# A change to a kernel

A Trainium2 kernel in Tile. Each change is traced through the code before it is run; then its result is given, and at the end why.

## The inputs

From the reference program:

~~~python
kernel_name = 'mk_adaln_ffn_d2_seqx_r8_8a9123'
~~~

The reference program's inputs, by name, type and shape:

~~~text
x: float32 [128, 32, 256]
itok_B_0_6: int32 [128]
itok_B_1_198: int32 [128]
L0_cond_W: float32 [256, 256]
L0_cond_A: float32 [8, 16, 256]
L0_cond_Bm: float32 [8, 256, 16]
L0_cond_scalings: float32 [8]
L0_ffn_gate_w: float32 [8, 256]
L0_ffn_w1: float32 [8, 128, 256]
L0_ffn_w2: float32 [8, 256, 128]
L0_ffn_w3: float32 [8, 128, 256]
L0_ffn_ws1: float32 [128, 256]
L0_ffn_ws2: float32 [256, 128]
L0_ffn_ws3: float32 [128, 256]
L1_cond_weights: float32 [200, 32, 32]
L1_ffn_w_up: float32 [512, 256]
L1_ffn_w_down: float32 [256, 512]
~~~

## The kernel

This version passes the check below. Parts that the changes do not touch are left out, as marked.

~~~python
from contextlib import ExitStack
import concourse.bass as bass
import concourse.tile as tile
from concourse import mybir
from concourse._compat import with_exitstack
F32 = mybir.dt.float32
BF16 = mybir.dt.bfloat16
I32 = mybir.dt.int32
AF = mybir.ActivationFunctionType
ALU = mybir.AluOpType
AX = mybir.AxisListType
P = 128
D = 256
B, T = 128, 32
NT = B * T // P
GT = 4
NG = NT // GT
GB = GT * P // T
E = 8
FF = 512
# ... lines 21 to 27 stand in the diff
    tc: tile.TileContext,
    x: bass.AP,
    idx0: bass.AP,
    idx1: bass.AP,
    W: bass.AP,
    A: bass.AP,
    Bm: bass.AP,
    scal: bass.AP,
    gate_w: bass.AP,
    w1: bass.AP,
    w2: bass.AP,
    w3: bass.AP,
    ws1: bass.AP,
    ws2: bass.AP,
    ws3: bass.AP,
    cw: bass.AP,
    w_up: bass.AP,
    w_down: bass.AP,
    consts: bass.AP,
    out: bass.AP,
):
    nc = tc.nc
    PSUM = bass.MemoryType.PSUM
    xt = x.rearrange("b t d -> (b t) d").rearrange("(g n p) d -> g p n d", p=P, n=GT)
    ot = out.rearrange("b t d -> (b t) d").rearrange("(g n p) d -> g p n d", p=P, n=2)
    cpool = ctx.enter_context(tc.tile_pool(name="cpool", bufs=1))
    small = ctx.enter_context(tc.tile_pool(name="small", bufs=3))
    turn = [0]
    def evac(dst, src):
        turn[0] += 1
        if turn[0] % 2:
            nc.vector.tensor_copy(dst, src)
        else:
            nc.scalar.copy(dst, src)
    cst = cpool.tile([P, NCONST], F32, name="cst")
    nc.sync.dma_start(cst, consts)
    ident = cst[:, C_ID : C_ID + P]
    had = cst[:, C_H : C_H + P]
# ... lines 66 to 72 stand in the diff
    dnT = cpool.tile([P, 4, D], BF16, name="dnT")
# ... lines 74 to 92 stand in the diff
            gn = stage.tile([E, D], F32, name="gn")
            i0 = stage.tile([P, B], I32, name="i0")
            i1 = stage.tile([P, B], I32, name="i1")
            sb = stage.tile([P, E], F32, name="sb")
            w1n = stage.tile([P, E, D], F32, name="w1n")
            w3n = stage.tile([P, E, D], F32, name="w3n")
            w2n = stage.tile([P, E, 2, P], F32, name="w2n")
            ws1n = stage.tile([P, D], F32, name="ws1n")
            ws3n = stage.tile([P, D], F32, name="ws3n")
# ... lines 102 to 123 stand in the diff
            nc.scalar.dma_start(w1n, w1.rearrange("e h d -> h e d"))
            nc.scalar.dma_start(w3n, w3.rearrange("e h d -> h e d"))
# ... lines 126 to 151 stand in the diff
            nc.vector.tensor_tensor(stmp, sb, cst[:, C_E16 : C_E16 + E], ALU.mult)
            nc.vector.tensor_reduce(scol, stmp, AX.X, ALU.add)
            nc.vector.tensor_scalar(
                mask, i0, cst[:, C_N16 : C_N16 + 1], scol, ALU.is_equal, ALU.mult
# ... lines 156 to 164 stand in the diff
                for c in range(2):
                    nc.tensor.transpose(
                        pt[:, k * D + c * P : k * D + (c + 1) * P],
# ... lines 168 to 174 stand in the diff
                    pt[:, k * P : (k + 1) * P], an[:, k * P : (k + 1) * P], ident
                )
                nc.tensor.transpose(
                    pt[:, D + k * P : D + (k + 1) * P],
                    bn[:, k].rearrange("p n r -> p (n r)"),
# ... lines 180 to 192 stand in the diff
                    pt = bank(ps_t, "t", f"pt_x{g}_{k}")
                    for n in range(GT):
                        nc.tensor.transpose(
                            pt[:, n * P : (n + 1) * P],
# ... lines 197 to 206 stand in the diff
                nc.vector.tensor_tensor(
                    xa.rearrange("p (b t) -> p b t", t=T),
                    pa.rearrange("p (b t) -> p b t", t=T),
# ... lines 210 to 245 stand in the diff
                sj = s.unsqueeze(2).to_broadcast([P, GT, E, E])
                se = s.unsqueeze(3).to_broadcast([P, GT, E, E])
                gt = small.tile([P, GT, E, E], F32, tag="gt", name=f"gt{g}")
                eq = small.tile([P, GT, E, E], F32, tag="eq", name=f"eq{g}")
                nc.vector.tensor_tensor(gt, sj, se, ALU.is_gt)
                nc.vector.tensor_tensor(eq, sj, se, ALU.is_equal)
                eqf = eq.rearrange("p n e j -> p n (e j)")
                nc.vector.tensor_tensor(
                    eqf,
                    eqf,
                    tri.rearrange("p e j -> p (e j)").unsqueeze(1).to_broadcast([P, GT, E * E]),
                    ALU.mult,
                )
# ... lines 259 to 284 stand in the diff
                    for i, src in enumerate((ws1n, ws3n)):
                        nc.tensor.transpose(
                            pt[:, k * D + i * P : k * D + (i + 1) * P],
# ... lines 288 to 298 stand in the diff
                flat = [upn.rearrange("p j d -> p (j d)"), dnn.rearrange("p j d -> p (j d)")]
                for i in range(2):
                    nc.vector.tensor_reduce(
                        part[:, i],
                        flat[i].rearrange("p (a b) -> p a b", a=16),
                        AX.X,
                        ALU.add,
                        apply_absolute_value=True,
                    )
                nc.vector.tensor_reduce(rs, part, AX.X, ALU.add)
                pw = ps_l.tile([P, 2], F32, tag="l", name="pw")
                nc.tensor.matmul(pw, ones, rs, start=True, stop=True)
                wscale = stage.tile([P, 2], F32, name="wscale")
                wrec = stage.tile([P, 2], F32, name="wrec")
                nc.vector.tensor_scalar(wscale, pw, 1.0 / (FF * D), EPS, ALU.mult, ALU.max)
                nc.vector.reciprocal(wrec, wscale)
                nc.vector.tensor_scalar(kq, wscale, 1.0 / QB, None, ALU.mult)
                for i in range(2):
                    nc.vector.tensor_scalar(
                        flat[i], flat[i], wrec[:, i : i + 1], 1.0, ALU.mult, ALU.min
                    )
                    nc.vector.tensor_scalar(flat[i], flat[i], -1.0, MAGIC, ALU.max, ALU.add)
                for k in range(2):
                    pt = bank(ps_t, "t", f"pt_up{k}")
                    for j in range(4):
                        nc.tensor.transpose(
                            pt[:, j * P : (j + 1) * P], upn[:, j, k * P : (k + 1) * P], ident
                        )
                    nc.vector.tensor_scalar(upT[:, k], pt, -MAGIC, None, ALU.add)
                for h in range(2):
                    pt = bank(ps_t, "t", f"pt_dn{h}")
                    for i in range(2):
                        f = 2 * h + i
                        for j in range(2):
                            nc.tensor.transpose(
                                pt[:, i * D + j * P : i * D + (j + 1) * P],
                                dnn[:, j, f * P : (f + 1) * P],
                                ident,
                            )
                    nc.vector.tensor_scalar(
                        dnT[:, 2 * h : 2 * h + 2].rearrange("p f d -> p (f d)"),
                        pt,
                        -MAGIC,
# ... lines 342 to 437 stand in the diff
    ps_q = ctx.enter_context(tc.tile_pool(name="ps_q", bufs=2, space=PSUM))
    ps_u = ctx.enter_context(tc.tile_pool(name="ps_u", bufs=2, space=PSUM))
    ps_r = ctx.enter_context(tc.tile_pool(name="ps_r", bufs=2, space=PSUM))
    TG = 2 * P
    def x_of(n):
        return xg[n // GT][:, n % GT]
    def clip_round(v):
        nc.vector.tensor_scalar(v, v, MAGIC + QB, MAGIC - QB, ALU.min, ALU.max)
    def condition(g):
        pa = ps_a.tile([P, 2, TG], F32, tag="a", name=f"py{g}")
        for i in range(2):
            n = 2 * g + i
            for k in range(2):
                nc.tensor.matmul(
                    pa[:, k, i * P : (i + 1) * P],
                    x_of(n)[:, k * P : (k + 1) * P],
                    bd[:, n],
                    start=True,
                    stop=True,
                )
        yT = work.tile([P, 2, TG], F32, tag="yT", name=f"yT{g}")
        nc.scalar.copy(yT, pa)
        return yT
    def quantize1(g, yT):
        pf = ps_a.tile([P, 2, D], F32, tag="a", name=f"pf{g}")
# ... lines 463 to 471 left out
        m = small.tile([P, 2], F32, tag="m", name=f"m{g}")
        sc = small.tile([P, 2], F32, tag="sc", name=f"sc{g}")
        s1 = small.tile([P, 2], F32, tag="s1", name=f"s1_{g}")
        s2 = small.tile([P, 2], F32, tag="s2", name=f"s2_{g}", bufs=6)
        nc.vector.tensor_reduce(m, pf, AX.X, ALU.max, apply_absolute_value=True)
        nc.vector.tensor_scalar(m, m, EPS, None, ALU.max)
        nc.vector.reciprocal(sc, m)
        nc.vector.tensor_scalar(sc, sc, QB, None, ALU.mult)
        nc.vector.tensor_scalar(s1, m, kq[:, 0:1], None, ALU.mult)
        nc.vector.scalar_tensor_tensor(s2, s1, FF**-0.5, s1, ALU.mult, ALU.mult)
        q1 = work.tile([P, 2, D], F32, tag="q1", name=f"q1_{g}")
        for i in range(2):
            nc.scalar.activation(
                q1[:, i], pf[:, i], AF.Identity, bias=magic, scale=sc[:, i : i + 1]
# ... lines 486 to 488 left out
    def up(g, q1):
        pq = ps_q.tile([P, 2, TG], F32, tag="q", name=f"pq{g}")
        for k in range(2):
            for i in range(2):
                nc.tensor.transpose(
                    pq[:, k, i * P : (i + 1) * P], q1[:, i, k * P : (k + 1) * P], ident
                )
        qT = work.tile([P, 2, TG], BF16, tag="qT", name=f"qT{g}")
        nc.vector.tensor_scalar(qT, pq, -MAGIC, None, ALU.add)
        r = work.tile([P, 4, TG], F32, tag="r", name=f"r{g}")
        for h in range(2):
            pu = ps_u.tile([P, 2, TG], F32, tag="u", name=f"pu{g}_{h}")
# ... lines 501 to 512 left out
        a = work.tile([P, 4, TG], F32, tag="a4", name=f"a{g}")
        b = work.tile([P, 4, TG], F32, tag="b4", name=f"b{g}")
        rv = r.rearrange("p (s v) t -> p s v t", v=2)
        av = a.rearrange("p (s v) t -> p s v t", v=2)
        nc.gpsimd.tensor_tensor(av[:, :, 0], rv[:, :, 0], rv[:, :, 1], ALU.add)
        nc.gpsimd.tensor_tensor(av[:, :, 1], rv[:, :, 0], rv[:, :, 1], ALU.subtract)
        nc.vector.tensor_tensor(b[:, 0:2], a[:, 0:2], a[:, 2:4], ALU.add)
        nc.vector.tensor_tensor(b[:, 2:4], a[:, 0:2], a[:, 2:4], ALU.subtract)
        return b
    def quantize2(g, b, s2):
        q2 = work.tile([P, 2, FF], F32, tag="q2", name=f"q2_{g}")
        dq = small.tile([P, 2], F32, tag="dq", name=f"dq{g}")
        for i in range(2):
            pr = ps_r.tile([P, FF], F32, tag="r", name=f"pr{g}_{i}")
# ... lines 527 to 534 left out
            m = small.tile([P, 1], F32, tag="m2", name=f"m2_{g}_{i}")
            sc = small.tile([P, 1], F32, tag="sc2", name=f"sc2_{g}_{i}")
            s2i = s2[:, i : i + 1]
            nc.vector.tensor_reduce(m, pr, AX.X, ALU.max, apply_absolute_value=True)
            nc.vector.tensor_scalar(m, m, s2i, EPS, ALU.mult, ALU.max)
            nc.vector.reciprocal(sc, m)
            nc.vector.tensor_scalar(sc, sc, s2i, QB, ALU.mult, ALU.mult)
            nc.vector.tensor_scalar(dq[:, i : i + 1], m, kq[:, 1:2], None, ALU.mult)
            nc.scalar.activation(q2[:, i], pr, AF.Identity, bias=magic, scale=sc)
        clip_round(q2)
        return q2, dq
    def down2(g, q2, dq):
        pd = ps_a.tile([P, 2, D], F32, tag="a", name=f"pd{g}")
        o = work.tile([P, 2, D], F32, tag="o", name=f"o{g}")
        for i in range(2):
            pq = ps_q.tile([P, 4, P], F32, tag="q", name=f"pq2_{g}_{i}")
            for f in range(4):
                nc.tensor.transpose(pq[:, f], q2[:, i, f * P : (f + 1) * P], ident)
            qT = work.tile([P, 4, P], BF16, tag="qT2", name=f"qT2_{g}_{i}")
            nc.scalar.activation(qT, pq, AF.Copy, bias=-MAGIC)
            for f in range(4):
                nc.tensor.matmul(pd[:, i], qT[:, f], dnT[:, f], start=(f == 0), stop=(f == 3))
        for i in range(2):
            nc.vector.scalar_tensor_tensor(
                o[:, i], pd[:, i], dq[:, i : i + 1], x_of(2 * g + i), ALU.mult, ALU.add
# ... lines 560 to 563 left out
    for s in range(G3 + 4):
        if s >= 4:
            down2(s - 4, *q2.pop(s - 4))
        if 3 <= s < G3 + 3:
            q2[s - 3] = quantize2(s - 3, b4.pop(s - 3), s2s.pop(s - 3))
        if 2 <= s < G3 + 2:
            b4[s - 2] = up(s - 2, q1.pop(s - 2))
        if 1 <= s < G3 + 1:
            q1[s - 1], s2s[s - 1] = quantize1(s - 1, y.pop(s - 1))
# ... lines 573 to 588 left out
    "L0_ffn_ws3",
    "L1_cond_weights",
    "L1_ffn_w_up",
    "L1_ffn_w_down",
]
def _constants():
    import numpy as np
    h = np.ones((1, 1), np.float32)
    while h.shape[0] < P:
        h = np.block([[h, h], [h, -h]])
    c = np.zeros((P, NCONST), np.float32)
    p = np.arange(P)
    e = np.arange(E)
    c[:, C_ID : C_ID + P] = np.eye(P)
    c[:, C_H : C_H + P] = h
    c[:, C_HS : C_HS + 3 * P] = np.concatenate([h, h, -h], axis=1) / 16.0
    c[:, C_TRI : C_TRI + E * E] = (e[None, :] < e[:, None]).reshape(1, -1)
# ... lines 606 to 611 stand in the diff
    import concourse.bacc as bacc
    from concourse.bass_utils import run_bass_kernel_spmd
    nc = bacc.Bacc("TRN2", target_bir_lowering=False, num_devices=1)
    arrays, args = {}, []
    for name in _INS + ["consts"]:
        a = np.ascontiguousarray(_constants() if name == "consts" else inputs[name])
        arrays[f"in_{name}"] = a
        args.append(
            nc.dram_tensor(f"in_{name}", a.shape, mybir.dt.from_np(a.dtype), kind="ExternalInput").ap()
        )
    args.append(nc.dram_tensor("out_0", (B, T, D), F32, kind="ExternalOutput").ap())
    with tile.TileContext(nc) as tc:
        tile_kernel(tc, *args)
    r = run_bass_kernel_spmd(nc, [arrays], core_ids=[0])
    return r.results[0]["out_0"]
~~~

## The check

Each version is built for the chip and then run in the instruction-level simulator with its race detector on. The run must end, and the outputs must be finite and agree with the reference within bounds. A version can fail by a data race, a semaphore race, a deadlock, NaN or inf, wrong values, a read of memory that it has not written, or a refusal by the build. The simulator fills memory that was never written with NaN and refuses most reads of bytes that still belong to an earlier tile. Tile gives a tile its slot at its first write; tiles of one tag take their slots in the order in which the code first writes them, while other ready work may be reordered; a deadlock over slots is found when the kernel is built. The race detector takes semaphore waits and drains, with what follows from them, as order. Queue order serves between TensorE's matmuls and transposes, except in the row-tile case below; on another engine it does not order a compute instruction's write after an earlier compute instruction's read, whatever the distance. It also counts as data races, when nothing orders them, two engines on one PSUM bank and 32-partition quadrant, reads included; two matmuls from different row tiles of one tiling mode into one bank and quadrant; and two Pool instructions in which different Q7 cores both read or both write the same 16 partitions, the cores being counted from each operand's start partition. A wait on an engine's compute instruction covers its earlier compute instructions. Most reads of SBUF or PSUM bytes last written under another tensor's name are refused, padding included.

## Change 1, to the kernel above

~~~diff
--- before.py
+++ after.py
@@ -21,7 +21,12 @@
 EPS = 1e-5
 QB = 127.0
 MAGIC = 12582912.0
-C_ID, C_H, C_HS, C_TRI, C_E16, C_N16, C_C32, NCONST = 0, 128, 256, 640, 704, 712, 713, 714
+NSLOT = 72
+REG = B * T
+ROW = D + E
+WCOL = 3 * D
+C_ID, C_H, C_HS, C_TRI, C_E16, C_N16, C_C32 = 0, 128, 256, 640, 704, 712, 713
+C_U, C_EREG, C_EW, C_EI, C_I, NCONST = 714, 842, 850, 858, 866, 866 + NSLOT
 @with_exitstack
 def tile_kernel(
     ctx: ExitStack,
@@ -66,7 +71,6 @@
     had256 = [cst[:, C_HS : C_HS + D], cst[:, C_HS + P : C_HS + P + D]]
     tri = cst[:, C_TRI : C_TRI + 64].rearrange("p (e j) -> p e j", j=E)
     xg = [cpool.tile([P, GT, D], F32, name=f"x{g}") for g in range(NG)]
-    comb = [cpool.tile([P, GT, E], F32, name=f"comb{g}") for g in range(NG)]
     bd = cpool.tile([P, NT, P], F32, name="bd")
     wg = cpool.tile([P, NT, T], F32, name="wg")
     upT = cpool.tile([P, 2, FF], BF16, name="upT")
@@ -74,19 +78,31 @@
     ones = cpool.tile([P, P], F32, name="ones")
     magic = cpool.tile([P, 1], F32, name="magic")
     kq = cpool.tile([P, 2], F32, name="kq")
+    dest = cpool.tile([P, NG, 2, GT], I32, name="dest")
+    slot = cpool.tile([P, NG, 2, GT], I32, name="slot")
     nc.gpsimd.memset(ones, 1.0)
     nc.gpsimd.memset(magic, MAGIC)
+    dram = ctx.enter_context(tc.tile_pool(name="dram", bufs=1, space=bass.MemoryType.DRAM))
+    xs = dram.tile([E * REG, ROW], F32, name="xs")
+    ys = dram.tile([NSLOT * P, D], F32, name="ys")
     with tc.tile_pool(name="moe", bufs=1) as moe:
-        hT = [moe.tile([P, 2, GT * P], F32, name=f"hT{g}") for g in range(NG)]
-        w13T = [moe.tile([P, 2, 512], F32, name=f"w13T{j}") for j in range(4)]
-        w13T.append(moe.tile([P, 2, 256], F32, name="w13Ts"))
-        w2T = [moe.tile([P, 2, D], F32, name=f"w2T{j}") for j in range(4)]
-        w2T.append(moe.tile([P, 1, D], F32, name="w2Ts"))
+        hc = [moe.tile([P, GT, ROW], F32, name=f"hc{g}") for g in range(NG)]
+        wall = moe.tile([P, E * WCOL], F32, name="wall")
+        wv = wall.rearrange("p (e w) -> p e w", w=WCOL)
+        ws13 = moe.tile([P, 2, 2, P], F32, name="ws13")
+        ws2T = moe.tile([P, D], F32, name="ws2T")
+        cum = moe.tile([P, NG + 1, E], BF16, name="cum")
+        onb = moe.tile([P, P], BF16, name="onb")
+        upper = moe.tile([P, P], BF16, name="upper")
+        oh = moe.tile([P, NSLOT, E], F32, name="oh")
+        tab = moe.tile([P, 2, NSLOT], I32, name="tab")
         with tc.tile_pool(name="stage", bufs=1) as stage, tc.tile_pool(
             name="work1", bufs=2
-        ) as work, tc.tile_pool(name="ps_t", bufs=3, space=PSUM) as ps_t, tc.tile_pool(
-            name="ps_m", bufs=3, space=PSUM
-        ) as ps_m, tc.tile_pool(name="ps_l", bufs=2, space=PSUM) as ps_l:
+        ) as work, tc.tile_pool(name="ps_t", bufs=2, space=PSUM) as ps_t, tc.tile_pool(
+            name="ps_a", bufs=1, space=PSUM
+        ) as ps_a, tc.tile_pool(name="ps_m", bufs=4, space=PSUM) as ps_m, tc.tile_pool(
+            name="ps_l", bufs=1, space=PSUM
+        ) as ps_l:
             wn = stage.tile([P, 2, D], F32, name="wn")
             an = stage.tile([P, D], F32, name="an")
             bn = stage.tile([P, 2, E, 16], F32, name="bn")
@@ -102,22 +118,22 @@
             ws2n = stage.tile([P, 2, P], F32, name="ws2n")
             upn = stage.tile([P, 4, D], F32, name="upn")
             dnn = stage.tile([P, 2, FF], F32, name="dnn")
+            nc.scalar.dma_start(wn, W.rearrange("(c p) d -> p c d", p=P))
             nc.sync.dma_start(xg[0], xt[0])
-            nc.scalar.dma_start(wn, W.rearrange("(c p) d -> p c d", p=P))
-            nc.scalar.dma_start(an, A.rearrange("n r d -> (n r) d"))
             for c in range(2):
                 nc.scalar.dma_start(
                     bn[:, c], Bm[:, c * P : (c + 1) * P, :].rearrange("n p r -> p n r")
                 )
             nc.scalar.dma_start(gn, gate_w)
+            nc.sync.dma_start(an, A.rearrange("n r d -> (n r) d"))
             nc.gpsimd.dma_start(
                 i0, idx0.rearrange("(o b) -> o b", o=1).partition_broadcast(P)
             )
             nc.gpsimd.dma_start(
-                i1, idx1.rearrange("(o b) -> o b", o=1).partition_broadcast(P)
+                sb, scal.rearrange("(o e) -> o e", o=1).partition_broadcast(P)
             )
             nc.gpsimd.dma_start(
-                sb, scal.rearrange("(o e) -> o e", o=1).partition_broadcast(P)
+                i1, idx1.rearrange("(o b) -> o b", o=1).partition_broadcast(P)
             )
             for g in range(1, NG):
                 nc.sync.dma_start(xg[g], xt[g])
@@ -126,26 +142,13 @@
             nc.scalar.dma_start(ws1n, ws1)
             nc.scalar.dma_start(ws3n, ws3)
             nc.scalar.dma_start(ws2n, ws2.rearrange("(c p) h -> p c h", p=P))
+            for e in range(E):
+                nc.sync.dma_start(w2n[:, e], w2[e].rearrange("(c p) h -> p c h", p=P))
             nc.sync.dma_start(upn, w_up.rearrange("(j p) d -> p j d", p=P))
             nc.sync.dma_start(dnn, w_down.rearrange("(j p) f -> p j f", p=P))
-            for e in range(E):
-                nc.sync.dma_start(w2n[:, e], w2[e].rearrange("(c p) h -> p c h", p=P))
-            off = stage.tile([P, NT], I32, name="off")
-            i1v = i1.rearrange("p (g q) -> p q g", q=4)
-            for q in range(4):
-                s = slice(32 * q, 32 * q + 32)
-                nc.vector.tensor_scalar(
-                    off[s, :], i1v[s, q, :], 32.0, cst[s, C_C32 : C_C32 + 1], ALU.mult, ALU.add
-                )
-            cw_rows = cw.rearrange("s c d -> (s c) d")
-            nc.gpsimd.memset(bd, 0.0)
-            for n in range(NT):
-                nc.gpsimd.indirect_dma_start(
-                    out=wg[:, n, :],
-                    out_offset=None,
-                    in_=cw_rows,
-                    in_offset=bass.IndirectOffsetOnAxis(ap=off[:, n : n + 1], axis=0),
-                )
+            nc.gpsimd.memset(onb, 1.0)
+            nc.gpsimd.memset(cum[:, 0], 0.0)
+            nc.vector.tensor_copy(upper, cst[:, C_U : C_U + P])
             scol = stage.tile([P, 1], F32, name="scol")
             stmp = stage.tile([P, E], F32, name="stmp")
             mask = stage.tile([P, B], F32, name="mask")
@@ -156,9 +159,9 @@
             )
             def bank(pool, tag, name):
                 return pool.tile([P, 512], F32, tag=tag, name=name)
-            WT = stage.tile([P, 2, D], F32, name="WT")
+            WT = stage.tile([P, 2, ROW], F32, name="WT")
             AT = stage.tile([P, 2, P], F32, name="AT")
-            BT = stage.tile([P, D], F32, name="BT")
+            BT = stage.tile([P, ROW], F32, name="BT")
             GW = stage.tile([P, 2, E], F32, name="GW")
             pt = bank(ps_t, "t", "pt_w")
             for k in range(2):
@@ -168,7 +171,7 @@
                         wn[:, c, k * P : (k + 1) * P],
                         ident,
                     )
-            evac(WT.rearrange("p k o -> p (k o)"), pt)
+            evac(WT[:, :, :D], pt.rearrange("p (k o) -> p k o", k=2))
             pt = bank(ps_t, "t", "pt_ab")
             for k in range(2):
                 nc.tensor.transpose(
@@ -180,13 +183,27 @@
                     ident,
                 )
             evac(AT.rearrange("p k o -> p (k o)"), pt[:, :D])
-            evac(BT, pt[:, D:])
+            evac(BT[:, :D], pt[:, D:])
             pt = bank(ps_t, "t", "pt_g")
             for k in range(2):
                 nc.tensor.transpose(
                     pt[:, k * E : (k + 1) * E], gn[:, k * P : (k + 1) * P], ident[:E, :E]
                 )
             evac(GW.rearrange("p k o -> p (k o)"), pt[:, : 2 * E])
+            pt = bank(ps_t, "t", "pt_gw")
+            for k in range(3):
+                for c in range(2):
+                    nc.tensor.matmul(
+                        pt[:, k * E : (k + 1) * E],
+                        wn[:, c, k * P : (k + 1) * P]
+                        if k < 2
+                        else bn[:, c].rearrange("p n r -> p (n r)"),
+                        GW[:, c],
+                        start=(c == 0),
+                        stop=(c == 1),
+                    )
+            evac(WT[:, :, D:], pt[:, : 2 * E].rearrange("p (k e) -> p k e", k=2))
+            evac(BT[:, D:], pt[:, 2 * E : 3 * E])
             def transpose_x(g):
                 xT = work.tile([P, 2, GT * P], F32, tag="xT", name=f"xT{g}")
                 for k in range(2):
@@ -197,10 +214,10 @@
                             xg[g][:, n, k * P : (k + 1) * P],
                             ident,
                         )
-                    evac(xT[:, k], pt)
+                    nc.scalar.copy(xT[:, k], pt)
                 return xT
             def project(g, xT):
-                pa = bank(ps_m, "m", f"pa{g}")
+                pa = bank(ps_a, "a", f"pa{g}")
                 for k in range(2):
                     nc.tensor.matmul(pa, AT[:, k], xT[:, k], start=(k == 0), stop=(k == 1))
                 xa = work.tile([P, GT * P], F32, tag="xa", name=f"xa{g}")
@@ -210,36 +227,19 @@
                     mask[:, g * GB : (g + 1) * GB].unsqueeze(2).to_broadcast([P, GB, T]),
                     ALU.mult,
                 )
-                phs = []
-                for c in range(2):
-                    ph = bank(ps_m, "m", f"ph{g}_{c}")
+                for n in range(GT):
+                    cols = slice(n * P, (n + 1) * P)
+                    ph = ps_m.tile([P, ROW], F32, tag="m", name=f"ph{g}_{n}")
                     for k in range(2):
                         nc.tensor.matmul(
-                            ph,
-                            WT[:, k, c * P : (c + 1) * P],
-                            xT[:, k],
-                            start=(k == 0),
-                            stop=False,
-                        )
-                    phs.append(ph)
-                for c, ph in enumerate(phs):
-                    nc.tensor.matmul(
-                        ph, BT[:, c * P : (c + 1) * P], xa, start=False, stop=True
-                    )
-                    evac(hT[g][:, c], ph)
+                            ph, xT[:, k, cols], WT[:, k], start=(k == 0), stop=False
+                        )
+                    nc.tensor.matmul(ph, xa[:, cols], BT, start=False, stop=True)
+                    nc.scalar.copy(hc[g][:, n], ph)
             def route(g):
-                pl = ps_l.tile([P, GT, E], F32, tag="l", name=f"pl{g}")
-                for n in range(GT):
-                    for k in range(2):
-                        nc.tensor.matmul(
-                            pl[:, n],
-                            hT[g][:, k, n * P : (n + 1) * P],
-                            GW[:, k],
-                            start=(k == 0),
-                            stop=(k == 1),
-                        )
+                lg = hc[g][:, :, D:]
                 s = small.tile([P, GT, E], F32, tag="s", name=f"s{g}")
-                nc.vector.tensor_scalar(s, pl, -88.0, None, ALU.max)
+                nc.vector.tensor_scalar(s, lg, -88.0, None, ALU.max)
                 nc.scalar.activation(s, s, AF.Exp, scale=-1.0)
                 nc.vector.tensor_scalar(s, s, 1.0, None, ALU.add)
                 nc.vector.reciprocal(s, s)
@@ -259,26 +259,71 @@
                 nc.vector.tensor_tensor(gt, gt, eq, ALU.add)
                 rank = small.tile([P, GT, E], F32, tag="rank", name=f"rank{g}")
                 nc.vector.tensor_reduce(rank, gt, AX.X, ALU.add)
-                nc.vector.scalar_tensor_tensor(comb[g], rank, 2.0, s, ALU.is_lt, ALU.mult)
-            def expert_weights(j):
+                chosen = small.tile([P, GT, E], BF16, tag="ch", name=f"chosen{g}")
+                nc.vector.tensor_scalar(chosen, rank, 2.0, None, ALU.is_lt)
+                nc.vector.scalar_tensor_tensor(lg, rank, 2.0, s, ALU.is_lt, ALU.mult)
+                before = small.tile([P, GT, E], BF16, tag="before", name=f"before{g}")
+                nc.vector.tensor_copy(before[:, 0], cum[:, g])
+                for n in range(1, GT):
+                    nc.vector.tensor_tensor(
+                        before[:, n], before[:, n - 1], chosen[:, n - 1], ALU.add
+                    )
+                nc.vector.tensor_tensor(
+                    cum[:, g + 1], before[:, GT - 1], chosen[:, GT - 1], ALU.add
+                )
+                pp = ps_l.tile([P, GT, E], F32, tag="l", name=f"pp{g}")
+                nc.tensor.matmul(pp, upper, chosen, start=True, stop=False)
+                nc.tensor.matmul(pp, onb, before, start=False, stop=True)
+                row = small.tile([P, GT, E], F32, tag="row", name=f"row{g}")
+                nc.vector.tensor_tensor(
+                    row,
+                    pp,
+                    cst[:, C_EREG : C_EREG + E].unsqueeze(1).to_broadcast([P, GT, E]),
+                    ALU.add,
+                )
+                pick = small.tile([P, 2, GT, E], F32, tag="pick", name=f"pick{g}")
+                for i in range(2):
+                    nc.vector.scalar_tensor_tensor(
+                        pick[:, i], rank, float(i), row, ALU.is_equal, ALU.mult
+                    )
+                df = small.tile([P, 2, GT], F32, tag="df", name=f"df{g}")
+                nc.vector.tensor_reduce(df, pick, AX.X, ALU.add)
+                nc.vector.tensor_copy(dest[:, g], df)
+                for n in range(GT):
+                    for i in range(2):
+                        ins = nc.gpsimd.indirect_dma_start(
+                            out=xs,
+                            out_offset=bass.IndirectOffsetOnAxis(
+                                ap=dest[:, g, i, n : n + 1], axis=0
+                            ),
+                            in_=hc[g][:, n],
+                            in_offset=None,
+                        ).ins
+                        tc.declare_no_dep(ins, group="xs", reason="every pair has its own row")
+                        tc.add_to_no_dep_group("xs", ins)
+            def expert_weights(e):
+                pt = bank(ps_t, "t", f"pt_13_{e}")
                 for k in range(2):
-                    pt = bank(ps_t, "t", f"pt_13_{j}_{k}")
-                    for i, (src, e) in enumerate(
-                        ((w1n, 2 * j), (w1n, 2 * j + 1), (w3n, 2 * j), (w3n, 2 * j + 1))
-                    ):
+                    for i, src in enumerate((w1n, w3n)):
                         nc.tensor.transpose(
-                            pt[:, i * P : (i + 1) * P], src[:, e, k * P : (k + 1) * P], ident
-                        )
-                    evac(w13T[j][:, k], pt)
-                pt = bank(ps_t, "t", f"pt_2_{j}")
-                for i in range(2):
-                    for c in range(2):
-                        nc.tensor.transpose(
-                            pt[:, i * D + c * P : i * D + (c + 1) * P],
-                            w2n[:, 2 * j + i, c],
+                            pt[:, k * D + i * P : k * D + (i + 1) * P],
+                            src[:, e, k * P : (k + 1) * P],
                             ident,
                         )
-                evac(w2T[j].rearrange("p e d -> p (e d)"), pt)
+                evac(wv[:, e, : 2 * D], pt)
+                if e % 2:
+                    pt = bank(ps_t, "t", f"pt_2_{e}")
+                    for i in range(2):
+                        for c in range(2):
+                            nc.tensor.transpose(
+                                pt[:, i * D + c * P : i * D + (c + 1) * P],
+                                w2n[:, e - 1 + i, c],
+                                ident,
+                            )
+                    evac(
+                        wv[:, e - 1 : e + 1, 2 * D :],
+                        pt.rearrange("p (i d) -> p i d", i=2),
+                    )
             def shared_weights():
                 pt = bank(ps_t, "t", "pt_s13")
                 for k in range(2):
@@ -288,11 +333,11 @@
                             src[:, k * P : (k + 1) * P],
                             ident,
                         )
-                evac(w13T[4].rearrange("p k f -> p (k f)"), pt)
+                evac(ws13.rearrange("p k i f -> p (k i f)"), pt)
                 pt = bank(ps_t, "t", "pt_s2")
                 for c in range(2):
                     nc.tensor.transpose(pt[:, c * P : (c + 1) * P], ws2n[:, c], ident)
-                evac(w2T[4][:, 0], pt[:, :D])
+                evac(ws2T, pt[:, :D])
             def ternary_weights():
                 rs = stage.tile([P, 2], F32, name="rs")
                 part = stage.tile([P, 2, 16], F32, name="part")
@@ -342,96 +387,260 @@
                         None,
                         ALU.add,
                     )
-            def block_diagonal():
+            def conditions():
+                off = stage.tile([P, NT], I32, name="off")
+                i1v = i1.rearrange("p (g q) -> p q g", q=4)
+                for q in range(4):
+                    s = slice(32 * q, 32 * q + 32)
+                    nc.vector.tensor_scalar(
+                        off[s, :],
+                        i1v[s, q, :],
+                        32.0,
+                        cst[s, C_C32 : C_C32 + 1],
+                        ALU.mult,
+                        ALU.add,
+                    )
+                cw_rows = cw.rearrange("s c d -> (s c) d")
+                nc.gpsimd.memset(bd, 0.0)
+                for n in range(NT):
+                    nc.gpsimd.indirect_dma_start(
+                        out=wg[:, n, :],
+                        out_offset=None,
+                        in_=cw_rows,
+                        in_offset=bass.IndirectOffsetOnAxis(ap=off[:, n : n + 1], axis=0),
+                    )
                 for q in range(4):
                     s = slice(32 * q, 32 * q + 32)
                     nc.gpsimd.tensor_copy(bd[s, :, s], wg[s, :, :])
+            def slot_table():
+                pc = ps_l.tile([P, E], F32, tag="l", name="pc")
+                nc.tensor.matmul(pc, onb, cum[:, NG], start=True, stop=True)
+                nt = stage.tile([P, E], F32, name="nt")
+                nc.vector.tensor_scalar(nt, pc, 1.0 / P, 127.0 / 256, ALU.mult, ALU.add)
+                nc.vector.tensor_scalar(nt, nt, MAGIC, -MAGIC, ALU.add, ALU.add)
+                st = stage.tile([P, E, E], F32, name="st")
+                first = stage.tile([P, E], F32, name="first")
+                last = stage.tile([P, E], F32, name="last")
+                nc.vector.tensor_tensor(
+                    st, tri, nt.unsqueeze(1).to_broadcast([P, E, E]), ALU.mult
+                )
+                nc.vector.tensor_reduce(first, st, AX.X, ALU.add)
+                nc.vector.tensor_tensor(last, first, nt, ALU.add)
+                it = cst[:, C_I : C_I + NSLOT].unsqueeze(2).to_broadcast([P, NSLOT, E])
+                ended = stage.tile([P, NSLOT, E], F32, name="ended")
+                nc.vector.tensor_tensor(
+                    oh, it, first.unsqueeze(1).to_broadcast([P, NSLOT, E]), ALU.is_ge
+                )
+                nc.vector.tensor_tensor(
+                    ended, it, last.unsqueeze(1).to_broadcast([P, NSLOT, E]), ALU.is_ge
+                )
+                nc.vector.tensor_tensor(oh, oh, ended, ALU.subtract)
+                base = stage.tile([P, E], F32, name="base")
+                nc.vector.scalar_tensor_tensor(
+                    base, first, -float(P), cst[:, C_EREG : C_EREG + E], ALU.mult, ALU.add
+                )
+                sums = stage.tile([P, 2, NSLOT], F32, name="sums")
+                for i, v in enumerate((cst[:, C_EW : C_EW + E], base)):
+                    nc.vector.tensor_tensor(
+                        ended, oh, v.unsqueeze(1).to_broadcast([P, NSLOT, E]), ALU.mult
+                    )
+                    nc.vector.tensor_reduce(sums[:, i], ended, AX.X, ALU.add)
+                nc.vector.tensor_copy(tab[:, 0], sums[:, 0])
+                nc.vector.scalar_tensor_tensor(
+                    tab[:, 1], cst[:, C_I : C_I + NSLOT], float(P), sums[:, 1], ALU.mult, ALU.add
+                )
+                return first
+            def slots_of_tokens(first):
+                nd = NG * 2 * GT
+                d = dest.rearrange("p g i n -> p (g i n)")
+                e32 = stage.tile([P, nd], I32, name="e32")
+                q32 = stage.tile([P, nd], I32, name="q32")
+                eh = stage.tile([P, nd, E], F32, name="eh")
+                ef = stage.tile([P, nd], F32, name="ef")
+                qf = stage.tile([P, nd], F32, name="qf")
+                nc.vector.tensor_single_scalar(e32, d, 12, ALU.logical_shift_right)
+                nc.vector.tensor_single_scalar(q32, d, REG - 1, ALU.bitwise_and)
+                nc.vector.tensor_copy(ef, e32)
+                nc.vector.tensor_copy(qf, q32)
+                nc.vector.tensor_tensor(
+                    eh,
+                    ef.unsqueeze(2).to_broadcast([P, nd, E]),
+                    cst[:, C_EI : C_EI + E].unsqueeze(1).to_broadcast([P, nd, E]),
+                    ALU.is_equal,
+                )
+                nc.vector.tensor_tensor(
+                    eh, eh, first.unsqueeze(1).to_broadcast([P, nd, E]), ALU.mult
+                )
+                nc.vector.tensor_reduce(ef, eh, AX.X, ALU.add)
+                nc.vector.scalar_tensor_tensor(
+                    slot.rearrange("p g i n -> p (g i n)"), ef, float(P), qf, ALU.mult, ALU.add
+                )
             xT = transpose_x(0)
             for g in range(NG):
                 nxt = transpose_x(g + 1) if g + 1 < NG else None
                 project(g, xT)
+                if g > 0:
+                    route(g - 1)
                 if 2 <= g < 6:
-                    expert_weights(g - 2)
+                    expert_weights(2 * g - 4)
+                    expert_weights(2 * g - 3)
                 elif g == 6:
                     shared_weights()
                 elif g == 7:
                     ternary_weights()
-                if g > 0:
-                    route(g - 1)
                 xT = nxt
             route(NG - 1)
-            block_diagonal()
+            first = slot_table()
+            slots_of_tokens(first)
+            conditions()
         with tc.tile_pool(name="work2", bufs=3) as work, tc.tile_pool(
-            name="ps_g", bufs=3, space=PSUM
-        ) as ps_g, tc.tile_pool(name="ps_h", bufs=3, space=PSUM) as ps_h, tc.tile_pool(
-            name="ps_o", bufs=2, space=PSUM
-        ) as ps_o:
-            outs = {}
-            def gate_up(n, j):
-                g, t = divmod(n, GT)
-                ne = 2 if j < 4 else 1
-                w = ne * P
-                pg = ps_g.tile([P, 512], F32, tag="g", name=f"pg{n}_{j}")
+            name="ps_t", bufs=2, space=PSUM
+        ) as ps_t, tc.tile_pool(name="ps_g", bufs=3, space=PSUM) as ps_g, tc.tile_pool(
+            name="ps_h", bufs=1, space=PSUM
+        ) as ps_h, tc.tile_pool(name="ps_o", bufs=2, space=PSUM) as ps_o:
+            def shared_up(g):
+                hT = work.tile([P, 2, GT * P], F32, tag="hT", name=f"hT{g}", bufs=2)
                 for k in range(2):
+                    pt = ps_t.tile([P, 512], F32, tag="t", name=f"pt_h{g}_{k}")
+                    for n in range(GT):
+                        nc.tensor.transpose(
+                            pt[:, n * P : (n + 1) * P],
+                            hc[g][:, n, k * P : (k + 1) * P],
+                            ident,
+                        )
+                    evac(hT[:, k], pt)
+                pgs = []
+                for i in range(2):
+                    pg = ps_g.tile([P, 512], F32, tag="g", name=f"pgs{g}_{i}")
+                    for k in range(2):
+                        nc.tensor.matmul(
+                            pg, ws13[:, k, i], hT[:, k], start=(k == 0), stop=(k == 1)
+                        )
+                    pgs.append(pg)
+                sil = work.tile([P, 512], F32, tag="sils", name=f"sils{g}", bufs=2)
+                hid = work.tile([P, 512], F32, tag="hids", name=f"hids{g}", bufs=2)
+                nc.scalar.activation(sil, pgs[0], AF.Silu)
+                nc.vector.tensor_tensor(hid, pgs[1], sil, ALU.mult)
+                return hid
+            def shared_down(g, hid):
+                for h in range(2):
+                    po = ps_o.tile([P, 2, D], F32, tag="o", name=f"pos{g}_{h}")
+                    for i in range(2):
+                        n = 2 * h + i
+                        nc.tensor.matmul(
+                            po[:, i], hid[:, n * P : (n + 1) * P], ws2T, start=True, stop=True
+                        )
+                    v = xg[g][:, 2 * h : 2 * h + 2]
+                    nc.vector.tensor_tensor(v, po, v, ALU.add)
+            regs = {}
+            why = "a sum over a one-hot row: one of eight columns, or one of 256 starts of tiles"
+            def reg(engine, which, j, most):
+                key = (engine, j // 16)
+                if key not in regs:
+                    lo = 16 * (j // 16)
+                    regs[key] = nc.values_load_multi_w_load_instructions(
+                        tab[0:1, which, lo : min(lo + 16, NSLOT)],
+                        engines=[engine],
+                        min_val=0,
+                        max_val=most,
+                        skip_runtime_bounds_check_because=why,
+                    )[1]
+                return regs[key][j % 16]
+            xts = {}
+            def fetch(u):
+                xin = work.tile([P, 2, ROW], F32, tag="xin", name=f"xin{u}", bufs=6)
+                for i in range(2):
+                    r = reg(mybir.EngineType.SP, 1, 2 * u + i, (E * REG) - P)
+                    nc.sync.dma_start(xin[:, i], xs[bass.ds(r, P), :])
+                xts[u] = xin
+            def turn_rows(u):
+                xin = xts[u]
+                pt = ps_t.tile([P, 2, 2, P], F32, tag="t", name=f"pt_s{u}")
+                for i in range(2):
+                    for k in range(2):
+                        nc.tensor.transpose(
+                            pt[:, i, k], xin[:, i, k * P : (k + 1) * P], ident
+                        )
+                xT = work.tile([P, 2, 2, P], F32, tag="xTs", name=f"xTs{u}")
+                evac(xT, pt)
+                cm = small.tile([P, 2, E], F32, tag="cm", name=f"cm{u}")
+                c = small.tile([P, 2], F32, tag="c", name=f"c{u}", bufs=4)
+                nc.vector.tensor_tensor(cm, xin[:, :, D:], oh[:, 2 * u : 2 * u + 2], ALU.mult)
+                nc.vector.tensor_reduce(c, cm, AX.X, ALU.add)
+                return xT, c
+            def gate_up(u, xT, c):
+                pg = ps_g.tile([P, 2, 2, P], F32, tag="g", name=f"pg{u}")
+                sil = work.tile([P, 2, P], F32, tag="sil", name=f"sil{u}")
+                hid = work.tile([P, 2, P], F32, tag="hid", name=f"hid{u}")
+                for i in range(2):
+                    w = reg(mybir.EngineType.PE, 0, 2 * u + i, (E - 1) * WCOL)
+                    for k in range(2):
+                        nc.tensor.matmul(
+                            pg[:, i].rearrange("p a f -> p (a f)"),
+                            xT[:, i, k],
+                            wall[:, bass.ds(w + k * D, D)],
+                            start=(k == 0),
+                            stop=(k == 1),
+                        )
+                    ci = c[:, i : i + 1]
+                    nc.scalar.activation(sil[:, i], pg[:, i, 0], AF.Silu, scale=ci)
+                    nc.vector.scalar_tensor_tensor(
+                        hid[:, i], pg[:, i, 1], ci, sil[:, i], ALU.mult, ALU.mult
+                    )
+                return hid
+            def turn_hidden(u, hid):
+                ph = ps_h.tile([P, 2, P], F32, tag="h", name=f"phd{u}")
+                for i in range(2):
+                    nc.tensor.transpose(ph[:, i], hid[:, i], ident)
+                hT = work.tile([P, 2, P], F32, tag="hidT", name=f"hidT{u}")
+                evac(hT, ph)
+                return hT
+            def down(u, hT):
+                po = ps_o.tile([P, 2, D], F32, tag="o", name=f"po{u}")
+                for i in range(2):
+                    w = reg(mybir.EngineType.PE, 0, 2 * u + i, (E - 1) * WCOL)
                     nc.tensor.matmul(
-                        pg[:, : 2 * w],
-                        hT[g][:, k, t * P : (t + 1) * P],
-                        w13T[j][:, k],
-                        start=(k == 0),
-                        stop=(k == 1),
-                    )
-                sil = work.tile([P, 2 * P], F32, tag="sil", name=f"sil{n}_{j}")
-                hid = work.tile([P, 2 * P], F32, tag="hid", name=f"hid{n}_{j}")
-                if j == 4:
-                    nc.scalar.activation(sil[:, :w], pg[:, :w], AF.Silu)
-                    nc.vector.tensor_tensor(hid[:, :w], pg[:, w : 2 * w], sil[:, :w], ALU.mult)
-                    return hid
-                for i in range(2):
-                    c = comb[g][:, t, 2 * j + i : 2 * j + i + 1]
-                    cols = slice(i * P, (i + 1) * P)
-                    nc.scalar.activation(sil[:, cols], pg[:, cols], AF.Silu, scale=c)
-                    nc.vector.scalar_tensor_tensor(
-                        hid[:, cols],
-                        pg[:, w + i * P : w + (i + 1) * P],
-                        c,
-                        sil[:, cols],
-                        ALU.mult,
-                        ALU.mult,
-                    )
-                return hid
-            def turn_hidden(n, j, hid):
-                ne = 2 if j < 4 else 1
-                ph = ps_h.tile([P, 2 * P], F32, tag="h", name=f"phd{n}_{j}")
-                for i in range(ne):
-                    cols = slice(i * P, (i + 1) * P)
-                    nc.tensor.transpose(ph[:, cols], hid[:, cols], ident)
-                hidT = work.tile([P, 2 * P], F32, tag="hidT", name=f"hidT{n}_{j}")
-                evac(hidT[:, : ne * P], ph[:, : ne * P])
-                return hidT
-            def down(n, j, hidT):
-                g, t = divmod(n, GT)
-                if j == 0:
-                    outs[n] = ps_o.tile([P, D], F32, tag="o", name=f"po{n}")
-                for i in range(2 if j < 4 else 1):
-                    nc.tensor.matmul(
-                        outs[n],
-                        hidT[:, i * P : (i + 1) * P],
-                        w2T[j][:, i],
-                        start=(j == 0 and i == 0),
-                        stop=(j == 4),
-                    )
-                if j == 4:
-                    xs = xg[g][:, t]
-                    nc.vector.tensor_tensor(xs, outs.pop(n), xs, ALU.add)
-            units = [(n, j) for n in range(NT) for j in range(5)]
-            hids, turned = {}, {}
-            for u in range(len(units) + 2):
-                if u < len(units):
-                    hids[u] = gate_up(*units[u])
-                if 1 <= u <= len(units):
-                    turned[u - 1] = turn_hidden(*units[u - 1], hids.pop(u - 1))
-                if u >= 2:
-                    down(*units[u - 2], turned.pop(u - 2))
+                        po[:, i], hT[:, i], wall[:, bass.ds(w + 2 * D, D)], start=True, stop=True
+                    )
+                y = work.tile([P, 2, D], F32, tag="y", name=f"y{u}")
+                evac(y, po)
+                nc.scalar.dma_start(
+                    ys[2 * u * P : (2 * u + 2) * P, :].rearrange("(i p) d -> p i d", p=P), y
+                )
+            hid = None
+            for g in range(NG + 1):
+                nxt = shared_up(g) if g < NG else None
+                if g > 0:
+                    shared_down(g - 1, hid)
+                hid = nxt
+            NU = NSLOT // 2
+            AHEAD = 4
+            for u in range(AHEAD):
+                fetch(u)
+            a, b, c_ = {}, {}, {}
+            for s in range(NU + 3):
+                if s + AHEAD < NU:
+                    fetch(s + AHEAD)
+                if s < NU:
+                    a[s] = turn_rows(s)
+                if 1 <= s < NU + 1:
+                    b[s - 1] = gate_up(s - 1, *a.pop(s - 1))
+                if 2 <= s < NU + 2:
+                    c_[s - 2] = turn_hidden(s - 2, b.pop(s - 2))
+                if 3 <= s:
+                    down(s - 3, c_.pop(s - 3))
+    def gather(g):
+        for i in range(2):
+            for n in range(GT):
+                nc.gpsimd.indirect_dma_start(
+                    out=xg[g][:, n],
+                    out_offset=None,
+                    in_=ys,
+                    in_offset=bass.IndirectOffsetOnAxis(ap=slot[:, g, i, n : n + 1], axis=0),
+                    compute_op=ALU.add,
+                )
+    for g in range(NG):
+        gather(g)
     G3 = NT // 2
     work = ctx.enter_context(tc.tile_pool(name="work3", bufs=2))
     ps_a = ctx.enter_context(tc.tile_pool(name="ps_a", bufs=2, space=PSUM))
@@ -606,6 +815,11 @@
     c[:, C_E16 : C_E16 + E] = p[:, None] // 16 == e[None, :]
     c[:, C_N16] = p // 16
     c[:, C_C32] = p % 32
+    c[:, C_U : C_U + P] = p[:, None] < p[None, :]
+    c[:, C_EREG : C_EREG + E] = e[None, :] * REG
+    c[:, C_EW : C_EW + E] = e[None, :] * WCOL
+    c[:, C_EI : C_EI + E] = e[None, :]
+    c[:, C_I : C_I + NSLOT] = np.arange(NSLOT)[None, :]
     return c
 def kernel(**inputs):
     import numpy as np
~~~

### Trace

1. Hunks in order.
 - Constants: NSLOT=72, REG=4096, ROW=264, WCOL=768, new columns of `cst`, NCONST=938.
 - `comb` is removed; `dest`, `slot`, DRAM tiles `xs` [32768, 264] and `ys` [9216, 256] are added.
 - `moe` pool: `hc`, `wall`, `ws13`, `ws2T`, `cum`, `onb`, `upper`, `oh`, `tab`. PSUM pools become ps_t 2, ps_a 1, ps_m 4, ps_l 1.
 - Input DMAs are reordered; the condition gather moves into `conditions()`.
 - `WT`/`BT` gain 8 gate columns, filled from `pt_gw`.
 - `project` writes token-major `hc`; `route` reads logits from it, ranks, counts and scatters rows to `xs`.
 - `expert_weights` takes one expert per call and writes into `wall`, the `w2` part for two experts at each odd `e`.
 - `slot_table` and `slots_of_tokens` are new; the second phase fetches `xs` tiles through registers, runs the chosen expert, stores `ys`; `gather` adds `ys` rows into `xg`.

2. Space. PSUM phase one: 2+1+4+1 = 8 banks, with `ph` at 264*4 = 1056 bytes, inside a bank. Phase two: 2+3+1+2 = 8. SBUF per partition in phase one: cpool about 62208, moe 64992, stage about 53536, work1 12288, small about 9632; together about 202656 against roughly 212992. That is about 10 KB of room.

3. Gate columns. Is `pt_gw` the right product? `wn[:, c, k*P:(k+1)*P]` as stationary with `GW[:, c]` sums over output features o = c*P+p, giving W^T gate^T for k=0,1, and B^T gate^T for k=2. The groups run one after another in the bank, each closed by `stop=(c == 1)` before the next start. A later start clears bits but not data. The two evacuations cover columns 256..263 of `WT` and `BT` before `project` reads 264 columns. Correct.

4. Route in place. `lg = hc[g][:, :, D:]` is read into `s`, then rewritten with `scalar_tensor_tensor(lg, rank, 2.0, s, ...)`, and scattered after that. The read precedes the write in traced order, and Tile adds the WAR and RAW edges. The row sent is h plus its 8 combine weights.

5. Row numbers. `before[:, n]` is the per-partition count of earlier tiles, at most 32, exact in BF16. `upper` (p<q) times `chosen` counts earlier partitions, and `onb` times `before` sums earlier tiles over partitions; both accumulate into `pp` over the same region. `row` adds e*4096. Largest value 32767, exact in fp32. `rank == 0` and `rank == 1` each pick one column, so `df` is that row, unique per pair. The no-dependency declaration between scatters therefore has no overlapping writes. Whether that group still orders the later read of `xs` rests on the builder; nothing printed exempts the fetch.

6. Table. `nt` is n/128 + 127/256 rounded by MAGIC: n=128 gives 1.496, rounding to 1; n=129 gives 1.504, rounding to 2. So `nt` is the ceiling. `first` is the exclusive sum through `tri`. For slot j of expert e, `tab[:, 1]` is 128*j - 128*first + 4096*e; `tab[:, 0]` is 768*e. With 8192 pairs there are at most 64+7 = 71 tiles, under 72. In `slots_of_tokens`, `d >> 12` is e and `d & 4095` the position, giving slot 128*first + position. Addresses agree with `ys`.

7. Which rows of `xs` has anyone written before `fetch` reads them? The only writers of `xs` are the scatters, one row for each chosen pair, 8192 of 32768 rows. There is no memset or DMA of zeros to `xs`. `fetch` reads `xs[bass.ds(r, P), :]`, always 128 rows. Expert 0 with, say, 1000 pairs has `nt`=8: slots 0 to 6 read rows 0..895, all written; slot 7 reads 896..1023, of which 1000..1023 were never written. The same holds for the last tile of any expert whose count is not a multiple of 128, nearly certain for routed data. Any surplus slot, such as 71, has `oh` all zero and reads from row 71*128 = 9088, in expert 2's region, possibly past its count.

8. Does a line mask those rows? `cm` multiplies their last eight columns by `oh`; NaN times 0 or 1 is NaN, so `c` is NaN on those partitions. `turn_rows` transposes all of `xin`, with the rows on partitions. A TensorE transpose is a MATMUL with transpose mode on, with identity as the other operand; the Trainium skill's TensorE page does not say whether NaN stays in its own column. At best it does, and then `pg` rows 104..127 of that tile are NaN through the gate matmuls; `Silu` with scale `ci` and the product `hid` are NaN too. `ys` receives NaN rows. If the transpose multiplies by zeros, the whole tile is spoilt.

9. Does it reach the output? `gather` names only rows in `slot`, at positions below the count, so padding rows of `ys` are not gathered when NaN stays in its lane. The final result could then be finite. But the NaN appears on the way, at the vector multiply into `cm`, the transposes and the activation, none of which discards its bad rows.

10. Registers. `reg` loads 16 values for each engine group; SP loads five groups and PE five, `gate_up` and `down` sharing PE groups through the cache. At s near 18, `down` still needs group 0 while `gate_up` is in group 1, so 32 values may be live. The printed lines do not show the allocator's limit. Bounds: 28672+3968+128 = 32768 fits `xs`; 7*768+768 = 6144 fits `wall`.

11. `gather` after `ys`: two accumulates into `xg[g][:, n]` (i=0,1) share a destination. The skill's DMA page warns that an accumulate loses a write landing between its read and its write; Tile's tracked WAW on the same tile gives a semaphore wait, issued on Pool. `shared_down` earlier updates the same `xg` on Vector, also tracked. The accumulate comes from GpSimd, the required queue.

12. Weighing. The address arithmetic, banks and space hold. The certain item is the padded read of `xs`: rows never written, filled with NaN by the simulator, fetched by DMA and fed to arithmetic. The forecast is a failure by NaN on the way, in the first partly filled expert tile. Being classed as an unwritten read is the near alternative; a pass needs DRAM scratch to be finite or NaN confined to unused rows to be tolerated.

Verdict before the run: it produces NaN or inf (chance of passing: 27 in 100).

### Result

The version produced NaN or inf.

~~~text
NonfiniteError: xs_84 has 20328 nan elements, 60.15625%
~~~

## Trying a fix

Step 7 found this. The 20328 NaN elements at 60.15625% make a read of 33792 elements, one [128, 264] fetch of `xs`, with 77 rows never written. Every row that a padded or surplus slot can name needs a finite value; filling `xs` before the scatters covers both kinds.

~~~diff
--- before.py
+++ after.py
@@ -148,4 +148,11 @@
             nc.sync.dma_start(dnn, w_down.rearrange("(j p) f -> p j f", p=P))
             nc.gpsimd.memset(onb, 1.0)
+            zr = stage.tile([P, ROW], F32, name="zr")
+            nc.vector.memset(zr, 0.0)
+            for e in range(E):
+                nc.sync.dma_start(
+                    xs[e * REG : (e + 1) * REG, :].rearrange("(n p) r -> p n r", p=P),
+                    zr.unsqueeze(1).to_broadcast([P, REG // P, ROW]),
+                )
             nc.gpsimd.memset(cum[:, 0], 0.0)
             nc.vector.tensor_copy(upper, cst[:, C_U : C_U + P])
~~~

The eight fills write all 32768 rows, so any 128-row fetch is finite, and zero rows give zero in `cm`, `hid` and `ys`. The fills stand outside the group "xs", so the scatters should wait for them. `zr` adds 1056 bytes to about 10 KB of room. The main risks are that the group loses the edge from a fill to a later scatter, that the repeated source is refused, or that a fault in the registers or the gathers now shows. Chance of passing: 68 in 100.

The patched version passed the check.

The pass confirms that rows which no scatter wrote were the fault, and that later phases, registers and gathers included, hold in the simulator; it was not run on a chip. The patch cures it. It makes the scatters wait for the fills, and it writes all 32768 rows, of which 8192 are written again. Zeroing only each count's tail, with surplus slots aimed at filled rows, would be the narrower place.

## Why change 1 failed

The check's rule decides: memory that was never written holds NaN, in DRAM scratch as elsewhere. A fixed-size read of `xs` therefore needs a writer for every row in its range, whether or not a later step uses the row.

Before the change no such scratch existed. Each expert ran over every token from `hT`, which `project` had written in full, and `comb` weighted the results.

On a chip the effect is unclear. `gather` names only rows below the counts, so finite leftovers that stay finite would be discarded. With NaN or inf leftovers the outcome depends on whether a transpose keeps them in one lane. Not run.

The trace in hindsight. The forecast was right. Step 7 decided it: it found the rows without a writer.

Step 9 is false in "the NaN appears on the way, at the vector multiply into `cm`": the message names `xs`, the DMA's source, before any arithmetic.

Step 10 is false in "At s near 18, `down` still needs group 0 while `gate_up` is in group 1": that holds at s = 9 and 10. At s = 18 they are in groups 1 and 2. Its "loads 16 values for each engine group" also fails for the fifth group, which loads 8 (72 − 64). The allocator's limit, which it left open, did not stop the patched version.

Step 8 is false in "transposes all of `xin`": `xin[:, i, k * P : (k + 1) * P]` with k = 0 and 1 covers 256 of the 264 columns, and the last eight go only to `cm`. It left the transpose's handling of NaN open; the failing run stopped earlier and the patched version feeds it no NaN, so neither settles it. Step 12's near alternative, an unwritten-read report, is settled: the report was nonfinite values.

To carry over. When a change scatters a data-dependent number of rows into scratch memory and reads it back in fixed 128-row tiles, check who writes the tail rows of each partial tile and the rows that surplus tiles address.
